# A change to a kernel

A Trainium2 kernel in raw Bass. Each change is traced through the code before it is run; then its result is given, and at the end why.

## The inputs

From the reference program:

~~~python
kernel_name = 'mk_seq_postln_d1_jaxref_r8_73ab13'
~~~

The reference program's inputs, by name, type and shape:

~~~text
L0_attn_x: float32 [2, 1024, 256]
L0_attn_qkv: float32 [256, 768]
L0_attn_o_proj: float32 [256, 256]
L0_attn_gamma: float32 [256]
L0_attn_beta: float32 [256]
L0_ffn_wq: float32 [256, 2048]
L0_ffn_bq: float32 [2048]
L0_ffn_wk: float32 [256, 2048]
L0_ffn_bk: float32 [2048]
L0_ffn_wv: float32 [256, 2048]
L0_ffn_bv: float32 [2048]
L0_ffn_wo: float32 [2048, 256]
L0_ffn_bo: float32 [256]
L0_ffn_ln1_w: float32 [256]
L0_ffn_ln1_b: float32 [256]
L0_ffn_ln2_w: float32 [256]
L0_ffn_ln2_b: float32 [256]
L0_ffn_w_gate: float32 [256, 4]
L0_ffn_we1: float32 [4, 256, 256]
L0_ffn_be1: float32 [4, 256]
L0_ffn_we2: float32 [4, 256, 256]
L0_ffn_be2: float32 [4, 256]
~~~

## The kernel

This version passes the check below. Parts that the changes do not touch are left out, as marked.

~~~python
from contextlib import ExitStack
import numpy as np
import concourse.bass as bass
from concourse import mybir
F32 = mybir.dt.float32
F32R = mybir.dt.float32r
BF16 = mybir.dt.bfloat16
ALU = mybir.AluOpType
ACT = mybir.ActivationFunctionType
AX = mybir.AxisListType
P = 128
BATCH, T, D = 2, 1024, 256
NT = T // P
KD = D // P
HEADS, HD = 16, 128
PAIRS = HEADS // 2
EXPERTS, INNER = 4, 256
EPS = 1e-5
CH = 512
# ... lines 20 to 25 stand in the diff
UNITS = 2 + BATCH * HEADS
LAST = UNITS - 1
HEAD_UNITS = range(2, UNITS)
def batch_of(u):
    return u if u < 2 else (u - 2) // 2 % 2
def pair_of(u):
    return (u - 2) // 4
def half_of(u):
    return u % 2
def unit_of(p, b, h):
    return 2 + 4 * p + 2 * b + h
def values_of(u):
    return u if u < 2 else 2 + (u - 2) // 2
def same_rows_before(u):
    if u in (2, 4):
        return None
    return u - 1 if u % 2 else u - 3
# ... lines 43 to 48 left out
class Event:
    def __init__(self, sem, order, step=1):
        self.sem, self.step, self.signalled = sem, step, 0
        self.place = {key: n for n, key in enumerate(order)}
    def at(self, *key):
        return (self.place[key] + 1) * self.step
    def up(self, *key):
        assert self.place[key] == self.signalled, key
        self.signalled += 1
        return self.step
class Steps:
    def __init__(self, sem):
        self.sem, self.n = sem, 0
    def next(self):
        self.n += 1
        return self.n
def build(nc, A):
    with ExitStack() as ctx:
        def sb(name, shape, dt=F32):
            return ctx.enter_context(nc.sbuf_tensor(name, shape, dt))
        def sem(name):
            return ctx.enter_context(nc.semaphore(name))
        def event(name, order, step=1):
            return Event(sem(name), list(order), step)
        spill = nc.dram_tensor("x1_rows", (BATCH, T, D), F32).ap()
        ps_s = ctx.enter_context(nc.psum_tensor("ps_s", [P, 4, CH], F32))
# ... lines 75 to 83 stand in the diff
        rope = sb("rope", [P, 2, T])
        cos_t, sin_t = rope[:, 0, :], rope[:, 1, :]
        x1_back = rope[:, :, :].rearrange("p a (t d) -> p (a t) d", d=D)
        ln_w = sb("ln_w", [P, 3, KD])
        ln_b = sb("ln_b", [P, 3, KD])
        be1 = sb("be1", [P, EXPERTS, 2])
        w_gate = sb("w_gate", [P, KD, EXPERTS])
        bqk = sb("bqk", [P, 2, HEADS])
        bv = sb("bv", [P, HEADS])
        bo = sb("bo", [P, D])
        bv_sum = sb("bv_sum", [P, D])
        bv_hi = sb("bv_hi", [P, D], F32R)
        bv_lo = sb("bv_lo", [P, D], F32R)
        ones = sb("ones", [P, P], F32R)
        bob = sb("bob", [P, 1, D])
        hT_hi = sb("hT_hi", [P, BATCH, KD, T], F32R)
        hT_lo = sb("hT_lo", [P, BATCH, KD, T], F32R)
        acc = sb("acc", [P, BATCH, NT, D])
        qk_hi = sb("qk_hi", [P, 2, 2, T], F32R)
        qk_lo = sb("qk_lo", [P, 2, 2, T], F32R)
# ... lines 104 to 109 left out
        prob_s = sb("prob_s", [P, 10 * P])
        prob_b = sb("prob_b", [P, 2, T])
# ... lines 112 to 137 left out
        nmax = sb("nmax", [P, 2, NT])
# ... lines 139 to 162 left out
        later = [key for key in ln_tiles if key[0] >= 1]
# ... lines 164 to 170 left out
        x_ld = {key: sem(f"x_ld_{key[0]}{key[1]}") for key in chunks}
# ... lines 172 to 188 left out
        ln_nmr = event("ln_nmr", [key for key in jobs if key[0] >= 5])
        ln_x1 = event("ln_x1", [key for key in jobs if key[0] in (2, 3)])
        rows_dve = event("rows_dve", [key for key in jobs if key[0] in (0, 1, 4)])
        rows_act = event("rows_act", [key for key in jobs if key[0] in (2, 3, 5)])
        rows_end = event("rows_end", [key for key in jobs if key[0] >= END_JOB])
# ... lines 194 to 232 left out
        s_mm = event("s_mm", tiles8)
        max_done = event("max_done", tiles8)
# ... lines 235 to 262 left out
        def flat(x):
            return x.rearrange("p a n -> p (a n)")
# ... lines 265 to 268 left out
        def score_bank(u, i):
            if i < 4:
                return [(i * CH, 0, (i + 1) * P)]
            width = (i + 1) * P // 2
            middle = i % 2 * 2 * CH + CH
            return [(middle - width, 0, width), (middle, width, width)]
        def score_range(i):
            if i < 4:
                return slice(i * CH, i * CH + (i + 1) * P)
            width = (i + 1) * P // 2
            middle = i % 2 * 2 * CH + CH
            return slice(middle - width, middle + width)
        all_scores = ps_s[:, :, :].rearrange("p a n -> p (a n)")
        def probs(i):
            if i < 4:
                first = (0, 1, 3, 6)[i] * P
                return prob_s[:, first:first + (i + 1) * P]
            return prob_b[:, i % 2, 0:(i + 1) * P]
        def transposed(i, j):
            first = 4 * j + (4 if i < 4 else 0)
            return slice(first, first + TG[i][j]), slice(i % 4 * P, (i % 4 + 1) * P)
# ... lines 290 to 293 left out
        def we_dst(m, e, n):
            x = ((qk_hi, qk_lo), (v_hi, v_lo))[m - 1][n]
            whole = x[:, 0].rearrange("p a n -> p (a n)")
            return whole[:, e * CH:(e + 1) * CH]
        def we1_part(n, e, k):
            return flat((qk_hi, qk_lo)[n][:, 0])[:, (2 * e + k) * INNER:(2 * e + k + 1) * INNER]
        def we2_part(n, e, k):
            return (v_hi, v_lo)[n][:, 0, 2 * e + k, :]
        def mid_part(n, u, i):
# ... lines 303 to 305 left out
            return (qk_hi, qk_lo)[n][:, 1, 0, i * CH:(i + 1) * CH]
# ... lines 307 to 318 left out
        def _(pe):
            freed = {"fold": fold_lo, "gate": gate_got, "pv": o_lo, "pvs": acc_done, "wo": acc_done, "mid": gelu_done}
            def take_bank(*use):
                n = len(shared)
                if n >= 2:
                    kind, *key = list(shared)[n - 2]
                    if kind == "q":
                        empty = first_lo if key[0] < 2 else cos_done
# ... lines 327 to 335 left out
                    if empty:
                        pe.wait_ge(empty.sem, empty.at(*key))
                shared[use] = n
                return ps_m[:, n % 2, :]
            def product(out, lhs, rhs, first, last):
                for k, (x, y) in enumerate(((0, 0), (0, 1), (1, 0))):
                    ins = pe.matmul(out, lhs[x], rhs[y], start=first and k == 0, stop=last and k == 2)
                return ins
            def fold_weights():
                pe.wait_ge(w_attn_ld, 16)
                for m in range(3):
                    out = take_bank("fold", m)
                    for d in range(KD):
                        for i in range(KD):
                            last = pe.transpose(out[:, d * D + i * P:d * D + (i + 1) * P],
                                                qkv_st[:, i, m * D + d * P:m * D + (d + 1) * P], ident[:, :])
                    last.then_inc(fold_mm.sem, fold_mm.up(m))
            def fold_products():
                for m, (x, y, ready) in enumerate(((0, 1, 1), (2, 3, 2))):
# ... lines 355 to 358 left out
                    for i in range(KD):
                        for d in range(KD):
                            part = slice(d * D + i * P, d * D + (i + 1) * P)
                            whole = slice(d * D, (d + 1) * D)
                            last = product(out[:, i * D:(i + 1) * D], (pT_hi[:, x, part], pT_lo[:, x, part]),
                                           (pT_hi[:, y, whole], pT_lo[:, y, whole]), d == 0, d == KD - 1)
                    last.then_inc(fold_mm.sem, fold_mm.up(3 + m))
            def fold_biases():
                out = take_bank("fold", 5)
                pe.wait_ge(bias_ld, 48)
                pe.transpose(out[:, 0:3 * HEADS], bias_st[0:3 * HEADS, :],
                             ident[0:3 * HEADS, 0:3 * HEADS]).then_inc(fold_mm.sem, fold_mm.up(5))
            def ln_transpose(job, c):
                ready = rows_event(job)
                pe.wait_ge(ready.sem, ready.at(job, c))
                for k in range(KD):
                    out = take_bank("ln", job, c, k) if job else ps_s[:, KD * c + k, :]
                    for t in range(TC):
                        last = pe.transpose(out[:, t * P:(t + 1) * P], rows[:, t, k * P:(k + 1) * P], ident[:, :])
# ... lines 378 to 381 left out
            def hT(b, k, cols):
                return hT_hi[:, b, k, cols], hT_lo[:, b, k, cols]
            def project_q(u, x):
# ... lines 385 to 387 left out
                if u < 2:
# ... lines 389 to 392 left out
                    for k in range(KD):
                        part = slice(j * P, (j + 1) * P)
                        last = product(out, (wo_hi[:, k, part], wo_lo[:, k, part]), hT(u, k, cols), k == 0, k == KD - 1)
                else:
# ... lines 397 to 403 left out
                    for k in range(KD):
                        last = product(out, (wqk_hi[:, h, j, k, :], wqk_lo[:, h, j, k, :]), hT(b, k, cols), k == 0, k == KD - 1)
                last.then_inc(qk_mm.sem, qk_mm.up(u, x))
            def project_v(s, g):
# ... lines 408 to 417 left out
                for t in range(2):
                    rows_ = slice((2 * g + t) * P, (2 * g + t + 1) * P)
                    for k in range(KD):
                        last = product(out[:, t * D:(t + 1) * D], hT(b, k, rows_), (wv_hi[:, k, :], wv_lo[:, k, :]),
                                       k == 0, k == KD - 1)
                last.then_inc(v_mm.sem, v_mm.up(s, g))
            def scores(u, i):
                if i >= 4:
                    free = (u, (1, 3, 4, 5)[i - 4])
                    pe.wait_ge(exp_done.sem, exp_done.at(*free))
                elif u:
                    pe.wait_ge(exp_done.sem, exp_done.at(u - 1, 6 + i // 2))
                else:
                    pe.wait_ge(ln_f.sem, ln_f.at(0, i // 2, i % 2))
                if i in (0, 4):
                    ready = first_lo if u < 2 else qk_lo_done
                    pe.wait_ge(ready.sem, ready.at(u, 1 if i == 0 else 3))
                s, tile = u % 2, slice(i * P, (i + 1) * P)
# ... lines 436 to 455 stand in the diff
                    m = t_mm.place[u, i, j]
                    if m >= 2:
                        pe.wait_ge(t_lo.sem, m - 1)
                    for k in range(size):
                        part = slice((4 * j + k) * P, (4 * j + k + 1) * P)
                        last = pe.transpose(t_bank(u, i, j)[:, k * P:(k + 1) * P], probs(i)[:, part], ident[:, :])
                    last.then_inc(t_mm.sem, t_mm.up(u, i, j))
            def first_outputs(u, c, g):
                out = take_bank("pvs", u, c, g)
                pe.wait_ge(v_lo_done.sem, v_lo_done.at(u, 2 * c + g))
                for t in range(2):
                    i = 4 * c + 2 * g + t
                    pe.wait_ge(t_lo.sem, t_lo.at(u, i, len(TG[i]) - 1))
                    cols = slice(i % 4 * P, (i % 4 + 1) * P)
                    for j in range(i + 1):
                        slot = j + (4 if c == 0 else 0)
                        last = product(out[:, t * D:(t + 1) * D], (pT_hi[:, slot, cols], pT_lo[:, slot, cols]),
                                       (v_hi[:, u, j, :], v_lo[:, u, j, :]), j == 0, j == i)
                last.then_inc(first_mm.sem, first_mm.up(u, c, g))
            def outputs(u, c):
# ... lines 476 to 479 left out
                tiles = TC * (c + 1)
                for j in range(tiles):
# ... lines 482 to 486 left out
                    last = product(out[:, off:CH], (v_hi[:, s, j, vals], v_lo[:, s, j, vals]),
                                   (pT_hi[:, slot, off:CH], pT_lo[:, slot, off:CH]), j == 0, j == tiles - 1)
                last.then_inc(pv_mm.sem, pv_mm.up(u, c))
            def out_project(u, c, g):
# ... lines 491 to 496 left out
                for t in range(2):
                    tile = slice((2 * g + t) * P, (2 * g + t + 1) * P)
                    last = product(out[:, t * D:(t + 1) * D], (oT_hi[:, tile], oT_lo[:, tile]),
# ... lines 500 to 516 left out
            def expert_in(b, u):
# ... lines 518 to 522 left out
                for i in range(2):
                    out = take_bank("mid", b, 2 * u + i)
                    part = slice(i * P, (i + 1) * P)
                    for k in range(KD):
                        last = product(out, (we1_part(0, e, k)[:, part], we1_part(1, e, k)[:, part]),
                                       hT(b, k, slice(c * CH, (c + 1) * CH)), k == 0, k == KD - 1)
                    last.then_inc(mid_mm.sem, mid_mm.up(b, 2 * u + i))
            def expert_out(b, u):
# ... lines 531 to 534 left out
                for g in range(2):
# ... lines 536 to 538 left out
                    elif n == 0:
                        pe.wait_ge(exp_done.sem, exp_done.at(LAST, NT - 1))
                    for t in range(2):
                        tile = slice((2 * g + t) * P, (2 * g + t + 1) * P)
                        for i in range(2):
                            last = product(ps_s[:, n % 4, t * D:(t + 1) * D],
                                           (mid_part(0, u, i)[:, tile], mid_part(1, u, i)[:, tile]),
                                           (we2_part(0, e, i), we2_part(1, e, i)), i == 0, i == 1)
                    last.then_inc(out_mm.sem, out_mm.up(b, n))
            def unit_0():
                fold_weights()
                ln_transpose(0, 0)
                fold_products()
                fold_biases()
                project_q(0, 0)
                project_q(0, 1)
                ln_transpose(0, 1)
# ... lines 556 to 609 stand in the diff
                transposes(1, 2)
# ... lines 611 to 629 stand in the diff
                first_outputs(1, 1, 0)
# ... lines 631 to 647 stand in the diff
                n = u + 1
# ... lines 649 to 655 stand in the diff
                    project_q(n, 0)
                else:
                    gate_logits(0, 1)
# ... lines 659 to 665 stand in the diff
                    out_project(u - 1, 1, 1)
                if more:
                    project_q(n, 1)
                outputs(u, 0)
                transposes(u, 4)
                if u == 2:
                    ln_transpose(3, 0)
                if more:
# ... lines 674 to 680 stand in the diff
                    bias_row()
                if more:
                    project_q(n, 3)
                else:
                    expert_in(0, 0)
                if v_next < VALUES:
                    project_v(v_next, 2 * half_of(u))
                if u == LAST - 1:
                    ln_transpose(4, 0)
                    gate_logits(0, 0)
# ... lines 691 to 697 stand in the diff
                if more:
# ... lines 699 to 706 stand in the diff
                    ln_transpose(4, 1)
                if not more:
                    expert_in(0, 1)
                outputs(u, 1)
            def experts():
                expert_out(0, 0)
                out_project(LAST, 1, 0)
                out_project(LAST, 1, 1)
                for b in range(BATCH):
                    for u in range(8):
                        if b == 0 and u == 1:
                            ln_transpose(5, 0)
                            gate_logits(1, 0)
                        if b == 0 and u == 4:
                            ln_transpose(5, 1)
                            gate_logits(1, 1)
# ... lines 723 to 735 left out
        def _(act):
# ... lines 737 to 742 left out
            def high_fold(m):
                act.wait_ge(fold_mm.sem, fold_mm.at(m))
                dst = (pT_hi[:, 0, :], pT_hi[:, 1, :], pT_hi[:, 2, :], flat(wo_hi[:, :, :]), flat(wv_hi[:, :, :]))[m]
                act.activation(dst, m_bank("fold", m), ACT.Identity,
                               scale=S1_SCALE if m == 0 else 1.0).then_inc(fold_hi.sem, fold_hi.up(m))
            def ln_affine(job, c):
                m, b = LN_VECTORS[job], job % 2
                for k in range(KD):
# ... lines 751 to 759 left out
                    act.activation(hf[:, k, :], src, ACT.Identity, bias=ln_b[:, m, k:k + 1],
                                   scale=ln_w[:, m, k:k + 1]).then_inc(ln_f.sem, ln_f.up(job, c, k))
                    if job:
                        act.activation(hT_hi[:, b, k, c * CH:(c + 1) * CH], src, ACT.Identity, bias=ln_b[:, m, k:k + 1],
                                       scale=ln_w[:, m, k:k + 1]).then_inc(hT_hi_act.sem, hT_hi_act.up(job, c, k))
            def ln_rows(job, c):
# ... lines 766 to 772 left out
                for t in range(TC):
                    if job in (2, 3):
                        ins = act.activation(rows[:, t, :], acc[:, b, TC * c + t, :], ACT.Identity, bias=zero[:, 0:1],
                                             scale=rstd[:, c, 1, t:t + 1])
                    else:
                        ins = act.activation(rows[:, t, :], acc[:, b, TC * c + t, :], ACT.Identity,
                                             bias=nmr[:, c, t:t + 1], scale=rstd[:, c, 0, t:t + 1])
                ins.then_inc(rows_act.sem, rows_act.up(job, c))
            def end_rows(b, c):
# ... lines 782 to 784 left out
                for t in range(TC):
                    ins = act.activation(out_st[:, TC * c + t, :], acc[:, b, TC * c + t, :], ACT.Identity,
                                         bias=nmr[:, c, t:t + 1], scale=rstd[:, c, 0, t:t + 1])
                ins.then_inc(rows_end.sem, rows_end.up(END_JOB + b, c))
            def high_first(u, x):
                j, c = QK_JC[x]
                act.wait_ge(qk_mm.sem, qk_mm.at(u, x))
                act.activation(qk_hi[:, u, j, c * CH:(c + 1) * CH], m_bank("q", u, x),
                               ACT.Copy).then_inc(first_hi.sem, first_hi.up(u, x))
            def add_bias(u, x):
# ... lines 795 to 800 left out
                act.activation(qb[:, x % 2, :], m_bank("q", u, x), ACT.Identity,
                               bias=bqk[:, j, head_:head_ + 1]).then_inc(qb_done.sem, qb_done.up(u, x))
            def high_qk(u, x):
                j, c = QK_JC[x]
                act.wait_ge(rope_done.sem, rope_done.at(u, x))
                act.activation(qk_hi[:, u % 2, j, c * CH:(c + 1) * CH], qc[:, ring3(u, x), :],
                               ACT.Copy).then_inc(qk_hi_done.sem, qk_hi_done.up(u, x))
            def high_values(s, g):
                act.wait_ge(v_mm.sem, v_mm.at(s, g))
                act.activation(flat(v_hi[:, s % 2, 2 * g:2 * g + 2, :]), m_bank("v", s, g),
                               ACT.Copy).then_inc(v_hi_done.sem, v_hi_done.up(s, g))
            def high_qk_weights(p, h):
# ... lines 813 to 815 left out
                act.activation(wqk_hi[:, h].rearrange("p j k n -> p (j k n)"), wst[:, 0, :], ACT.Copy,
                               scale=ROOT_SCALE).then_inc(wqk_hi_done.sem, wqk_hi_done.up(p, h))
            def high_v_weights(p):
                act.wait_ge(wv_ld.sem, wv_ld.at(p))
                act.wait_ge(v_mm.sem, v_mm.at(2 * p + 1, 3))
                act.activation(flat(wv_hi[:, :, :]), wst[:, 1, :],
                               ACT.Copy).then_inc(wv_hi_done.sem, wv_hi_done.up(p))
            def high_o_weights(p, h):
                act.wait_ge(wo_ld.sem, wo_ld.at(p, h))
                if p:
                    act.wait_ge(wo_mm.sem, wo_mm.at(unit_of(p - 1, 1, h), 1, 1))
                else:
                    act.wait_ge(qk_mm.sem, qk_mm.at(1, 3))
                act.activation(wo_hi[:, h], wo_st[:, :], ACT.Copy).then_inc(wo_hi_done.sem, wo_hi_done.up(p, h))
            def exponent(u, i):
                act.wait_ge(max_done.sem, max_done.at(u, i))
                if i >= 6:
                    act.wait_ge(t_mm.sem, t_mm.at(u, i - 2, 1))
# ... lines 834 to 840 stand in the diff
                    act.wait_ge(t_mm.sem, t_mm.at(u, i, j))
                    slots, cols = transposed(i, j)
                    act.activation(pT_hi[:, slots, cols],
                                   t_bank(u, i, j)[:, 0:size * P].rearrange("p (j q) -> p j q", q=P),
                                   ACT.Copy).then_inc(t_hi.sem, t_hi.up(u, i, j))
            def high_o(u, c):
                act.wait_ge(pv_mm.sem, pv_mm.at(u, c))
                act.activation(oT_hi[:, :], m_bank("pv", u, c), ACT.Copy).then_inc(o_hi.sem, o_hi.up(u, c))
            def high_expert(m, e):
                act.wait_ge(we_ld[e % 2].sem, we_ld[e % 2].at(m, e))
                if e == 0:
                    if m == 2:
                        act.wait_ge(pv_mm.sem, pv_mm.at(LAST - 2, 1))
                    else:
                        act.wait_ge(s_mm.sem, s_mm.at(LAST - 1, NT - 1))
                act.activation(we_dst(m, e, 0), wst[:, e % 2, :], ACT.Copy).then_inc(we_hi.sem, we_hi.up(m, e))
            def gelu_mid(b, n):
# ... lines 858 to 862 left out
                act.activation(gelu[:, n % 2, :], m_bank("mid", b, n), ACT.Gelu,
                               bias=be1[:, n // 2 % EXPERTS, n % 2:n % 2 + 1]).then_inc(gelu_done.sem, gelu_done.up(b, n))
            def high_mid(b, n):
# ... lines 866 to 869 left out
                elif u == 1:
                    act.wait_ge(s_mm.sem, s_mm.at(LAST, NT - 1))
# ... lines 872 to 880 left out
            def gate_exps(b, n):
                act.wait_ge(gate_in.sem, gate_in.at(b, n))
                if n == 0:
                    act.activation(prob4[:, :, :], logit[:, :, :], ACT.Exp).then_inc(gate_exp.sem, gate_exp.up(b, 0))
                else:
                    act.activation(e21[:, :, :], g1[:, :, :], ACT.Exp).then_inc(gate_exp.sem, gate_exp.up(b, 1))
# ... lines 887 to 973 left out
            def head(u):
                n = u + 1
                more, v_next = u < LAST, values_of(u) + 1
# ... lines 977 to 982 left out
                if more:
# ... lines 984 to 993 left out
                if more:
# ... lines 995 to 1005 left out
                if more:
# ... lines 1007 to 1014 left out
                if more:
# ... lines 1016 to 1020 left out
                if more:
# ... lines 1022 to 1031 left out
                if not more:
                    gate_exps(0, 1)
                high_p(u, 6)
                if more:
# ... lines 1036 to 1040 left out
                if more:
# ... lines 1042 to 1083 left out
        def _(dve):
# ... lines 1085 to 1087 left out
            def low_fold(m):
                if m == 5:
                    dve.wait_ge(fold_mm.sem, fold_mm.at(5))
                    src = m_bank("fold", 5)
                    dve.tensor_scalar(flat(bqk[:, :, :]), src[:, 0:2 * HEADS], ROOT_SCALE, None, ALU.mult)
# ... lines 1093 to 1095 left out
                hi = (pT_hi[:, 0, :], pT_hi[:, 1, :], pT_hi[:, 2, :], flat(wo_hi[:, :, :]), flat(wv_hi[:, :, :]))[m]
                lo = (pT_lo[:, 0, :], pT_lo[:, 1, :], pT_lo[:, 2, :], flat(wo_lo[:, :, :]), flat(wv_lo[:, :, :]))[m]
                dve.scalar_tensor_tensor(lo, m_bank("fold", m), S1_SCALE if m == 0 else 1.0, hi.bitcast(F32), ALU.mult,
                                         ALU.subtract).then_inc(fold_lo.sem, fold_lo.up(m))
            def ln_stats(job, c):
# ... lines 1101 to 1116 left out
                last = dve.tensor_scalar(var[:, c, 0, :], mv[:, c, :, 1], EPS, None, ALU.add)
                if job in (2, 3):
# ... lines 1119 to 1121 left out
                    last = dve.tensor_scalar(var[:, c, 1, :], recip[:, c, :], EPS, None, ALU.add)
# ... lines 1123 to 1152 left out
            def low_first(u, x):
# ... lines 1154 to 1156 left out
                dve.tensor_tensor(qk_lo[:, u, j, cols], m_bank("q", u, x), qk_hi[:, u, j, cols].bitcast(F32),
                                  ALU.subtract).then_inc(first_lo.sem, first_lo.up(u, x))
            def rotate(u, x):
# ... lines 1160 to 1167 left out
                dve.scalar_tensor_tensor(qc[:, ring3(u, x), :], m_bank("q", u, x), bqk[:, j, head_:head_ + 1],
                                         cos_t[:, c * CH:(c + 1) * CH], ALU.add,
                                         ALU.mult).then_inc(cos_done.sem, cos_done.up(u, x))
            def low_values(s, g):
                dve.wait_ge(v_hi_done.sem, v_hi_done.at(s, g))
                part = (slice(None), s % 2, slice(2 * g, 2 * g + 2), slice(None))
                dve.tensor_tensor(flat(v_lo[part]), m_bank("v", s, g), flat(v_hi[part]).bitcast(F32),
# ... lines 1175 to 1178 left out
                dve.scalar_tensor_tensor(wqk_lo[:, h].rearrange(whole), wst[:, 0, :], ROOT_SCALE,
                                         wqk_hi[:, h].rearrange(whole).bitcast(F32), ALU.mult,
                                         ALU.subtract).then_inc(wqk_lo_done.sem, wqk_lo_done.up(p, h))
            def add_value_bias(p, h):
                dve.wait_ge(wo_ld.sem, wo_ld.at(p, h))
                scale = bv[:, 2 * p + h:2 * p + h + 1]
                if (p, h) == (0, 0):
                    dve.wait_ge(fold_lo.sem, fold_lo.at(5))
                    ins = dve.tensor_scalar(bv_sum[:, :], wo_st[:, :], scale, None, ALU.mult)
                else:
                    n = bv_added.place[p, h]
                    dve.wait_ge(bv_added.sem, n)
                    ins = dve.scalar_tensor_tensor(bv_sum[:, :], wo_st[:, :], scale, bv_sum[:, :], ALU.mult, ALU.add)
                ins.then_inc(bv_added.sem, bv_added.up(p, h))
            def add_bias_row():
                dve.wait_ge(bob_mm, 1)
                dve.wait_ge(bo_ld, 16)
# ... lines 1196 to 1203 stand in the diff
                    slots, cols = transposed(i, j)
                    dve.tensor_tensor(pT_lo[:, slots, cols],
                                      t_bank(u, i, j)[:, 0:size * P].rearrange("p (j q) -> p j q", q=P),
                                      pT_hi[:, slots, cols].bitcast(F32), ALU.subtract).then_inc(t_lo.sem, t_lo.up(u, i, j))
            def low_o(u, c):
                dve.wait_ge(o_hi.sem, o_hi.at(u, c))
                dve.tensor_tensor(oT_lo[:, :], m_bank("pv", u, c), oT_hi[:, :].bitcast(F32),
                                  ALU.subtract).then_inc(o_lo.sem, o_lo.up(u, c))
            def invert(u, c):
                dve.wait_ge(exp_done.sem, exp_done.at(u, TC * c + TC - 1))
                dve.reciprocal(rinv[:, u % 2, tiles_of(c)], rsum[:, u % 2, tiles_of(c)]).then_inc(
                    rinv_done.sem, rinv_done.up(u, c))
            def accumulate(u, c, g):
                b = batch_of(u)
                if g == 0:
                    dve.wait_ge(rinv_done.sem, rinv_done.at(u, c))
# ... lines 1220 to 1231 left out
                for t in range(2):
                    tile = TC * c + 2 * g + t
                    last = dve.scalar_tensor_tensor(acc[:, b, tile, :], src[:, t * D:(t + 1) * D],
                                                    rinv[:, u % 2, tile:tile + 1], acc[:, b, tile, :], ALU.mult, ALU.add)
# ... lines 1236 to 1240 left out
            def gating_1(b):
                wide = [P, NT, EXPERTS]
                dve.wait_ge(gate_got.sem, gate_got.at(b, 1))
                link(dve.tensor_reduce(g1[:, :, :], logit[:, :, :], AX.X, ALU.max), gate_links)
                dve.tensor_tensor(logit[:, :, :], logit[:, :, :], g1[:, :, :].to_broadcast(wide),
                                  ALU.subtract).then_inc(gate_in.sem, gate_in.up(b, 0))
            def gating_2(b):
                wide = [P, NT, EXPERTS]
                dve.wait_ge(gate_exp.sem, gate_exp.at(b, 0))
                link(dve.tensor_reduce(g2[:, :, :], prob4[:, :, :], AX.X, ALU.add), gate_links)
                link(dve.reciprocal(g3[:, :, :], g2[:, :, :]), gate_links)
                link(dve.tensor_tensor(prob4[:, :, :], prob4[:, :, :], g3[:, :, :].to_broadcast(wide), ALU.mult), gate_links)
                for a in range(EXPERTS):
                    if a:
                        last = dve.tensor_tensor(beats[:, :, 0:a, a], prob4[:, :, a:a + 1].to_broadcast([P, NT, a]),
                                                 prob4[:, :, 0:a], ALU.is_gt)
                    if a + 1 < EXPERTS:
                        last = dve.tensor_tensor(beats[:, :, a + 1:, a],
                                                 prob4[:, :, a:a + 1].to_broadcast([P, NT, EXPERTS - 1 - a]),
                                                 prob4[:, :, a + 1:], ALU.is_ge)
                link(last, gate_links)
                link(dve.tensor_reduce(rank[:, :, :], beats[:, :, :, :], AX.X, ALU.add), gate_links)
# ... lines 1263 to 1265 left out
                dve.tensor_reduce(g4[:, :, :], rank[:, :, :], AX.X, ALU.add)
                link(dve.tensor_reduce(g2[:, :, :], prob4[:, :, :], AX.X, ALU.max), gate_links)
                dve.tensor_tensor(g1[:, :, :], g4[:, :, :], g2[:, :, :], ALU.subtract).then_inc(
                    gate_in.sem, gate_in.up(b, 1))
            def gating_3(b):
                wide = [P, NT, EXPERTS]
                dve.wait_ge(gate_exp.sem, gate_exp.at(b, 1))
                link(dve.tensor_scalar(g2[:, :, :], e21[:, :, :], 1.0, None, ALU.add), gate_links)
# ... lines 1274 to 1277 left out
                dve.tensor_tensor(comb[:, b, :, :], is1[:, :, :], is2[:, :, :], ALU.add).then_inc(gated.sem, gated.up(b))
            def mix(b, u):
# ... lines 1280 to 1285 left out
                for t in range(TC):
                    tile = TC * c + t
                    last = dve.scalar_tensor_tensor(acc[:, b, tile, :], be2[:, e, :], comb[:, b, tile, e:e + 1],
                                                    acc[:, b, tile, :], ALU.mult, ALU.add)
                last.then_inc(bias2.sem, bias2.up(b, u))
                for g in range(2):
# ... lines 1292 to 1295 left out
                    for t in range(2):
                        tile = TC * c + 2 * g + t
                        last = dve.scalar_tensor_tensor(acc[:, b, tile, :], ps_s[:, n % 4, t * D:(t + 1) * D],
                                                        comb[:, b, tile, e:e + 1], acc[:, b, tile, :], ALU.mult, ALU.add)
# ... lines 1300 to 1399 left out
            def head(u):
                n = u + 1
                more, v_next = u < LAST, values_of(u) + 1
# ... lines 1403 to 1412 left out
                if more:
# ... lines 1414 to 1429 left out
                if more:
# ... lines 1431 to 1439 left out
                if more:
# ... lines 1441 to 1451 left out
                if more:
# ... lines 1453 to 1457 left out
                if not more:
                    gating_3(0)
                low_p(u, 6)
                if more:
# ... lines 1462 to 1466 left out
                if more:
# ... lines 1468 to 1502 left out
                        if b == 1 and u == 2:
                            ln_apply(6, 1)
                        if b == 1 and u == 5:
                            ln_stats(7, 0)
                        if b == 1 and u == 6:
                            ln_apply(7, 0)
                        mix(b, u)
                ln_stats(7, 1)
                ln_apply(7, 1)
            dve.wait_ge(const_done, 1)
            unit_0()
            unit_1()
            for u in HEAD_UNITS:
                head(u)
            experts()
        @block.gpsimd
# ... lines 1519 to 1534 stand in the diff
            pool.memset(pT_lo[:, NT - 1, 2 * P:3 * P].bitcast(F32), 0.0).then_inc(const_done, 1)
            def ln_power(job, c):
                pool.wait_ge(ln_var.sem, ln_var.at(job, c))
                if 1 <= job <= END_JOB:
                    ready = rows_event(job - 1)
                    pool.wait_ge(ready.sem, ready.at(job - 1, c))
                elif job > END_JOB:
                    pool.wait_ge(rows_end.sem, rows_end.at(job - 1, c))
                n = 2 if job in (2, 3) else 1
                pool.tensor_tensor(flat(rstd[:, c, 0:n, :]), flat(var[:, c, 0:n, :]), minus_half[:, 0:n * TC],
                                   ALU.pow).then_inc(ln_rstd.sem, ln_rstd.up(job, c))
            def ln_low(job, c):
                b, cols = job % 2, slice(c * CH, (c + 1) * CH)
                for k in range(KD):
                    pool.wait_ge(hT_hi_act.sem, hT_hi_act.at(job, c, k))
                    pool.tensor_tensor(hT_lo[:, b, k, cols], hf[:, k, :], hT_hi[:, b, k, cols].bitcast(F32),
                                       ALU.subtract).then_inc(hT_lo_pool.sem, hT_lo_pool.up(job, c, k))
            def double(b, c):
                pool.wait_ge(rows_dve.sem, rows_dve.at(b, c))
                x = flat(acc[:, b, tiles_of(c), :])
                pool.tensor_tensor(x, x, x, ALU.add).then_inc(doubled.sem, doubled.up(b, c))
            def low_v_weights(p):
                pool.wait_ge(wv_hi_done.sem, wv_hi_done.at(p))
                pool.tensor_tensor(flat(wv_lo[:, :, :]), wst[:, 1, :], flat(wv_hi[:, :, :]).bitcast(F32),
# ... lines 1559 to 1563 left out
            def turn(u, x):
# ... lines 1565 to 1572 left out
                pool.tensor_tensor(qc[:, ring3(u, x), :], qc[:, ring3(u, x), :], qs[:, x % 2, :],
                                   ALU.add).then_inc(rope_done.sem, rope_done.up(u, x))
            def low_qk(u, x):
# ... lines 1576 to 1578 left out
                pool.tensor_tensor(qk_lo[:, u % 2, j, cols], qc[:, ring3(u, x), :], qk_hi[:, u % 2, j, cols].bitcast(F32),
# ... lines 1580 to 1584 left out
            def add_row(b, c):
# ... lines 1586 to 1589 left out
                pool.tensor_tensor(x, x, bob[:, :, :].to_broadcast([P, TC, D]),
                                   ALU.add).then_inc(bob_added.sem, bob_added.up(b, c))
            def add_x1(b, c):
# ... lines 1593 to 1595 left out
                x = flat(acc[:, b, tiles_of(c), :])
                pool.tensor_tensor(x, x, flat(x1_back[:, tiles_of(c), :]),
                                   ALU.add).then_inc(x1_added.sem, x1_added.up(b, c))
# ... lines 1599 to 1633 left out
            def head(u):
                n = u + 1
                more = u < LAST
# ... lines 1637 to 1647 left out
                if more:
# ... lines 1649 to 1651 left out
                if more:
# ... lines 1653 to 1663 left out
                if more:
# ... lines 1665 to 1672 left out
                if more:
# ... lines 1674 to 1716 left out
        def _(sp):
# ... lines 1718 to 1827 left out
            def experts():
# ... lines 1829 to 1832 left out
                sp.dma_start(flat(be2), A["L0_ffn_be2"].rearrange("e n -> (e n)").partition_broadcast(P)).then_inc(be2_ld, 16)
# ... lines 1834 to 1848 left out
def _rope_tables():
    inv = (np.float32(1.0) / np.float32(THETA) ** (np.arange(0, HD, 2, dtype=np.float32) / np.float32(HD))).astype(np.float32)
    angle = np.concatenate([inv, inv])[:, None] * np.arange(T, dtype=np.float32)[None, :]
    sign = np.where(np.arange(HD) < HD // 2, -1.0, 1.0).astype(np.float32)[:, None]
    return np.cos(angle).astype(np.float32), (np.sin(angle) * sign).astype(np.float32)
def kernel(**inputs):
# ... lines 1855 to 1863 left out
    dram["out"] = nc.dram_tensor("out_rows", (BATCH, T, D), F32, kind="ExternalOutput").ap()
# ... lines 1865 to 1867 left out
~~~

## The check

Each version is built for the chip and then run in the instruction-level simulator with its race detector on. The run must end, and the outputs must be finite and agree with the reference within bounds. A version can fail by a data race, a semaphore race, a deadlock, NaN or inf, wrong values, a read of memory that it has not written, or a refusal by the build. The simulator fills memory that was never written with NaN and refuses most reads of bytes that still belong to an earlier tile.

## Change 1, to the kernel above

~~~diff
--- before.py
+++ after.py
@@ -20,6 +20,7 @@
 NC = T // CH
 TC = CH // P
 MASKED = -1e30
+ABOVE_ALL = 3e38
 S1_SCALE = 1.0 / 16.0
 ROOT_SCALE = float(HD ** -0.25)
 THETA = 10000.0
@@ -75,9 +76,7 @@
         ps_t = ctx.enter_context(nc.psum_tensor("ps_t", [P, 2, CH], F32))
         ps_m = ctx.enter_context(nc.psum_tensor("ps_m", [P, 2, CH], F32))
         ident = sb("ident", [P, P])
-        ident_bf = sb("ident_bf", [P, P], BF16)
-        mask = sb("mask", [P, P])
-        mask_bf = sb("mask_bf", [P, P], BF16)
+        causal = sb("causal", [P, T], BF16)
         minus_half = sb("minus_half", [P, 2 * TC])
         zero = sb("zero", [P, 1])
         held = sb("held", [P, 1])
@@ -436,20 +435,15 @@
                 pieces = score_bank(u, i)
                 for first, key, width in pieces:
                     out = all_scores[:, first:first + width]
-                    diagonal = (first, key, width) == pieces[-1]
                     keys = slice(key, key + width)
                     if u < 2:
                         for j in range(KD):
-                            product(out, (qk_hi[:, s, j, tile], qk_lo[:, s, j, tile]), hT(u, j, keys),
-                                    j == 0, j == KD - 1 and not diagonal)
+                            last = product(out, (qk_hi[:, s, j, tile], qk_lo[:, s, j, tile]), hT(u, j, keys),
+                                    j == 0, j == KD - 1)
                     else:
-                        product(out, (qk_hi[:, s, 0, tile], qk_lo[:, s, 0, tile]),
-                                (qk_hi[:, s, 1, keys], qk_lo[:, s, 1, keys]), True, not diagonal)
-            def masks(u, *tiles):
-                for i in tiles:
-                    end = score_range(i).stop
-                    pe.matmul(all_scores[:, end - P:end], ident_bf[:, :], mask_bf[:, :], start=False,
-                              stop=True).then_inc(s_mm.sem, s_mm.up(u, i))
+                        last = product(out, (qk_hi[:, s, 0, tile], qk_lo[:, s, 0, tile]),
+                                       (qk_hi[:, s, 1, keys], qk_lo[:, s, 1, keys]), True, True)
+                last.then_inc(s_mm.sem, s_mm.up(u, i))
             def transposes(u, i):
                 pe.wait_ge(exp_done.sem, exp_done.at(u, i))
                 for j, size in enumerate(TG[i]):
@@ -556,54 +550,41 @@
                 project_v(0, 0)
                 project_v(0, 1)
                 scores(0, 0)
-                masks(0, 0)
                 scores(0, 1)
-                masks(0, 1)
                 project_q(0, 2)
                 project_q(0, 3)
                 scores(0, 2)
-                masks(0, 2)
                 scores(0, 3)
-                masks(0, 3)
                 transposes(0, 0)
                 transposes(0, 1)
                 project_v(0, 2)
                 scores(0, 4)
-                masks(0, 4)
                 transposes(0, 2)
                 transposes(0, 3)
                 project_v(0, 3)
                 first_outputs(0, 0, 0)
                 scores(0, 5)
-                masks(0, 5)
                 ln_transpose(1, 0)
                 first_outputs(0, 0, 1)
                 transposes(0, 4)
                 scores(0, 6)
-                masks(0, 6)
                 transposes(0, 5)
                 ln_transpose(1, 1)
                 scores(0, 7)
-                masks(0, 7)
                 project_q(1, 0)
                 project_q(1, 1)
                 transposes(0, 6)
                 first_outputs(0, 1, 0)
                 project_q(1, 2)
                 scores(1, 0)
-                masks(1, 0)
                 scores(1, 1)
-                masks(1, 1)
                 project_q(1, 3)
                 transposes(0, 7)
                 scores(1, 2)
-                masks(1, 2)
                 scores(1, 3)
-                masks(1, 3)
                 first_outputs(0, 1, 1)
             def unit_1():
                 scores(1, 4)
-                masks(1, 4)
                 transposes(1, 0)
                 transposes(1, 1)
                 project_v(1, 0)
@@ -611,19 +592,16 @@
                 transposes(1, 3)
                 project_v(1, 1)
                 scores(1, 5)
-                masks(1, 5)
                 first_outputs(1, 0, 0)
                 project_v(1, 2)
                 ln_transpose(2, 0)
                 first_outputs(1, 0, 1)
                 transposes(1, 4)
                 scores(1, 6)
-                masks(1, 6)
                 project_v(1, 3)
                 project_q(2, 0)
                 transposes(1, 5)
                 scores(1, 7)
-                masks(1, 7)
                 ln_transpose(2, 1)
                 project_q(2, 1)
                 transposes(1, 6)
@@ -631,17 +609,13 @@
                 project_q(2, 2)
                 project_v(2, 0)
                 scores(2, 0)
-                masks(2, 0)
                 scores(2, 1)
-                masks(2, 1)
                 project_q(2, 3)
                 project_v(2, 1)
                 transposes(1, 7)
                 project_v(2, 2)
                 scores(2, 2)
-                masks(2, 2)
                 scores(2, 3)
-                masks(2, 3)
                 project_v(2, 3)
                 first_outputs(1, 1, 1)
             def head(u):
@@ -649,7 +623,6 @@
                 more, v_next = u < LAST, values_of(u) + 1
                 scores(u, 4)
                 scores(u, 5)
-                masks(u, 4, 5)
                 transposes(u, 0)
                 transposes(u, 1)
                 if more:
@@ -659,7 +632,6 @@
                 if u > 2:
                     out_project(u - 1, 1, 0)
                 scores(u, 6)
-                masks(u, 6)
                 transposes(u, 2)
                 transposes(u, 3)
                 if u > 2:
@@ -674,7 +646,6 @@
                     project_q(n, 2)
                 out_project(u, 0, 0)
                 scores(u, 7)
-                masks(u, 7)
                 transposes(u, 5)
                 out_project(u, 0, 1)
                 if u == LAST - 2:
@@ -691,7 +662,6 @@
                 if more:
                     scores(n, 0)
                     scores(n, 1)
-                    masks(n, 0, 1)
                 transposes(u, 6)
                 if u == 2:
                     ln_transpose(3, 1)
@@ -699,8 +669,6 @@
                     scores(n, 2)
                     scores(n, 3)
                 transposes(u, 7)
-                if more:
-                    masks(n, 2, 3)
                 if v_next < VALUES:
                     project_v(v_next, 2 * half_of(u) + 1)
                 if u == LAST - 1:
@@ -834,7 +802,7 @@
                 elif u:
                     before = (u - 1, i) if i < 4 else (u - 1, i + 2)
                     act.wait_ge(t_mm.sem, t_mm.at(*before, len(TG[before[1]]) - 1))
-                act.activation(probs(i), all_scores[:, score_range(i)], ACT.Exp, bias=nmax[:, u % 2, i:i + 1],
+                act.activation(probs(i), all_scores[:, score_range(i)], ACT.Exp, bias=nmax[:, u % 2, i:i + 1], scale=-1.0,
                                accum_out=rsum[:, u % 2, i:i + 1]).then_inc(exp_done.sem, exp_done.up(u, i))
             def high_p(u, i):
                 for j, size in enumerate(TG[i]):
@@ -1196,8 +1164,9 @@
                 dve.tensor_tensor(bob[:, 0, :], m_bank("bob")[:, 0:D], bo[:, :], ALU.add).then_inc(bob_done, 1)
             def row_max(u, i):
                 dve.wait_ge(s_mm.sem, s_mm.at(u, i))
-                dve.tensor_reduce(nmax[:, u % 2, i:i + 1], all_scores[:, score_range(i)], AX.X, ALU.max,
-                                  negate=True).then_inc(max_done.sem, max_done.up(u, i))
+                s = all_scores[:, score_range(i)]
+                dve.tensor_tensor_reduce(s, s, causal[:, T - (i + 1) * P:T], -1.0, ABOVE_ALL, ALU.add, ALU.min,
+                                         accum_out=nmax[:, u % 2, i:i + 1]).then_inc(max_done.sem, max_done.up(u, i))
             def low_p(u, i):
                 for j, size in enumerate(TG[i]):
                     dve.wait_ge(t_hi.sem, t_hi.at(u, i, j))
@@ -1519,16 +1488,16 @@
         def _(pool):
             pool.memset(ident[:, :], 0.0)
             pool.memset(zero[:, :], 0.0)
-            pool.memset(mask[:, :], 0.0)
+            pool.memset(prob_s[:, 0:P], 0.0)
+            pool.memset(causal[:, :], 0.0)
             pool.memset(minus_half[:, :], -0.5).then_inc(const_done, 1)
             pool.wait_ge(const_done, 1)
             pool.affine_select(out=ident[:, :], in_=ident[:, :], compare_op=ALU.not_equal, fill=1.0,
                                base=0, pattern=[[-1, P]], channel_multiplier=1)
-            pool.affine_select(out=mask[:, :], in_=mask[:, :], compare_op=ALU.is_ge, fill=MASKED,
+            pool.affine_select(out=prob_s[:, 0:P], in_=prob_s[:, 0:P], compare_op=ALU.is_ge, fill=MASKED,
                                base=0, pattern=[[-1, P]], channel_multiplier=1).then_inc(const_done, 1)
             pool.wait_ge(const_done, 2)
-            pool.tensor_copy(ident_bf[:, :], ident[:, :])
-            pool.tensor_copy(mask_bf[:, :], mask[:, :])
+            pool.tensor_copy(causal[:, T - P:T], prob_s[:, 0:P])
             pool.memset(ones[:, :].bitcast(F32), 1.0)
             pool.memset(beats[:, :, :, :], 0.0)
             pool.memset(pT_hi[:, NT - 1, 2 * P:3 * P].bitcast(F32), 0.0)
~~~

### Trace

1. The hunks, in order.
   - `ABOVE_ALL = 3e38` is added.
   - `ident_bf`, `mask` and `mask_bf` go, and `causal` [128, 1024] bf16 comes.
   - `scores` closes every group with stop and increments `s_mm` on its last matmul. `masks` and all its calls are deleted.
   - `exponent` gains `scale=-1.0`.
   - `row_max` becomes `tensor_tensor_reduce`, in place on `all_scores` (`ps_s`), reading `causal` and writing `nmax`.
   - Pool builds the diagonal mask in `prob_s[:, 0:P]` and copies it to `causal[:, T-P:T]`.

2. Space. The removed buffers held 256 + 512 + 256 = 1024 bytes per partition, and `causal` takes 2048. Growth is 1024 bytes. The full total is in omitted lines, so it cannot be formed; growth is small.

3. `s_mm` order. `Event.up` asserts that the key's place equals the count. `scores` calls run (0,0) to (0,7), then (1,0) to (1,3) at the end of `unit_0`, (1,4) to (1,7), (2,0) to (2,3), and in each head 4, 5, 6, 7, then n's 0, 1, 2, 3. The old masks came in the same key order. With step 1, tile (0,0) gives value 1, (2,4) gives 21, and (33,7) gives 272. There is one increment per tile, because `last.then_inc` stands after the pieces loop. For i=4 with two pieces, `last` is the second piece's final matmul. The Trainium skill's TensorE page says matmuls complete in program order, so it covers piece one too.

4. Accumulation groups. Is a group left open or a partial sum lost? For u<2, start holds at j=0, k=0 and stop at j=1, k=2. For heads start and stop are both True in the single `product`. Tile 4: width 320, middle 512, columns 192:512 and 512:832, so banks 0 and 1. Tile 5: 1152:1536 and 1536:1920, banks 2 and 3. Tile 7: 1024:1536 and 1536:2048. Each piece is a closed group in its own bank. DVE's later write does not matter to the next group, whose first matmul has start set and overwrites.

5. Earlier signals and banks. In a head, `row_max(u,4)` may now run while `scores(u,5)` writes. DVE uses banks 0 and 1, PE banks 2 and 3. For the next unit, `row_max(n,0)` uses bank 0 beside `scores(n,1)` in bank 1, and `row_max(n,2)` bank 2 beside `scores(n,3)` in bank 3. `scores(u,6)` waits for `exp_done(u,4)` and `scores(u,7)` for `exp_done(u,5)`. `scores(n,0)` waits for `exp_done(u,6)` and `scores(n,2)` for `exp_done(u,7)`. ACT reads a tile only after its `max_done`, hence after DVE's in-place write. No bank is shared at the same time.

6. Did the late `masks(n, 2, 3)` carry an order over `transposes(u, 7)`? `exponent(n,2)` writes `prob_s[:, 384:768]` and waits on `t_mm` of (u,2) itself. `exponent(n,5)` waits for `t_mm` of (u,7). Tiles 6 and 7 wait for the second transpose group of tiles 4 and 5 in the same unit. `high_p` waits on its own `t_mm`, and `low_p` on `t_hi`. The explicit waits cover these buffers. The expert reuse waits on `s_mm.at(LAST - 1, NT - 1)` and `(LAST, NT - 1)` need all reads of `qk_hi` and `qk_lo` finished, and the last product is that read. Removing matmuls adds no wait, so no new cycle arises either.

7. The arithmetic. Arguments are `-1.0, ABOVE_ALL, ALU.add, ALU.min`. Read as scale, initial value, combine, reduce, the output is -(s + mask) and the accumulator is min(3e38, those), which is -max(s + mask). That is what the old `negate=True` reduction gave. `exponent` computes exp(-1.0 * out + nmax) = exp(s + mask - max). A masked element is about +1e30 in PSUM, finite, and its exponential is 0. Each row keeps its diagonal, so the min is an ordinary score. Whether the builder takes this argument order is not printed, and the Trainium skill does not say.

8. Mask columns. Tile 0 reads `causal[:, 896:1024]`, tile 3 `causal[:, 512:1024]`, tile 7 all 1024. The lengths are 128, 512 and 1024, matching `score_range`; tile 4 has 640 on both sides. The pieces lie next to each other in key order, so the diagonal block is always the final 128 columns. The pattern keeps p - column >= 0 and fills -1e30 above, as before. The bf16 value of -1e30 is finite and the same as `mask_bf` had.

9. Operand legality. One input is PSUM fp32 and the other SBUF bf16. The PSUM page of the Trainium skill permits one PSUM tensor input on VectorE and requires a 4-byte dtype for the write; `s` is fp32. In and out are the same access pattern, so each element is read before its own replacement. A PSUM operand excludes the two-port mode that splits a stream.

10. Who orders `causal` before DVE reads it? DVE's printed preamble waits only for `const_done` 1, while the copy comes after value 2 and the signal is value 3. That looks like a race. DVE does wait for `s_mm.at(0, 0)`, however. In the passing version PE read `mask_bf`, written by the same Pool position, in `masks(0, 0)`. Both `scores` and `masks` are printed whole and hold no constant wait, so PE's wait for value 3 likely lies in omitted lines ahead of `scores(0, 0)`. PE's `s_mm` increment therefore follows it, and DVE inherits the order. Every element of `causal` is written: the memset precedes value 1, and the copy replaces the last 128 columns after Pool has waited for 2.

11. Pool scratch. `prob_s[:, 0:P]` is cleared before value 1, selected before value 2, copied before value 3. ACT's first write there is `exponent(0, 0)`, through `max_done(0,0)`, `s_mm(0,0)` and PE's wait for 3. `transposes(0, 0)` reads it only after `exp_done(0,0)`. Whether an omitted line gives these bytes another early use as a view is not visible.

12. `nmax` reuse. `row_max(u,i)` writes slot u%2, last read by `exponent(u-2,i)`. PE could not reach unit u's scores before `exp_done(u-1, 6)` or later, on ACT's in-order stream, so the old reader has finished.

13. Weighing. No printed line gives a certain fault. The riskiest new access is DVE's read of `causal`, closed by `dve.wait_ge(s_mm.sem, s_mm.at(u, i))` through PE's earlier constant wait. What remains is the reduce call's exact meaning, hidden aliases of `prob_s`, and 1 KiB of growth. The forecast is that the check is passed.

Verdict before the run: it passes the check (chance of passing: 77 in 100).

### Result

The version passed the check. It also gave the right result on a Trainium2 chip.

## Why change 1 passed

A near version produced NaN or inf:

~~~text
NonfiniteError: dt.float32@ps_s_set+1024:[[2048, 128], [1, 1024]]_acted has 8128 nonfinite elements, 6.201171875%
~~~

From that version to this one (the hunks that bear on the fault; 16 others are left out):

~~~diff
--- before.py
+++ after.py
@@ -835,5 +803,5 @@
                     before = (u - 1, i) if i < 4 else (u - 1, i + 2)
                     act.wait_ge(t_mm.sem, t_mm.at(*before, len(TG[before[1]]) - 1))
-                act.activation(probs(i), all_scores[:, score_range(i)], ACT.Exp, bias=nmax[:, u % 2, i:i + 1],
+                act.activation(probs(i), all_scores[:, score_range(i)], ACT.Exp, bias=nmax[:, u % 2, i:i + 1], scale=-1.0,
                                accum_out=rsum[:, u % 2, i:i + 1]).then_inc(exp_done.sem, exp_done.up(u, i))
             def high_p(u, i):
@@ -1197,6 +1165,7 @@
             def row_max(u, i):
                 dve.wait_ge(s_mm.sem, s_mm.at(u, i))
-                (dve.tensor_tensor_reduce(all_scores[:, score_range(i)],all_scores[:, score_range(i)],flat(rope[:,:,:])[:,0:(i+1)*P],-1.0,3.0e38,ALU.add,ALU.min,accum_out=nmax[:, u % 2, i:i + 1])  if i==7 else dve.tensor_reduce(nmax[:, u % 2, i:i + 1], all_scores[:, score_range(i)], AX.X, ALU.max,
-                                  negate=True)).then_inc(max_done.sem, max_done.up(u, i))
+                s = all_scores[:, score_range(i)]
+                dve.tensor_tensor_reduce(s, s, causal[:, T - (i + 1) * P:T], -1.0, ABOVE_ALL, ALU.add, ALU.min,
+                                         accum_out=nmax[:, u % 2, i:i + 1]).then_inc(max_done.sem, max_done.up(u, i))
             def low_p(u, i):
                 for j, size in enumerate(TG[i]):
~~~

The change makes `row_max` write -(s + mask) back into PSUM, so every later reader must undo the sign. The reader is `exponent`, and `scale=-1.0` keeps it right. ACTIVATE computes func(scale * in + bias), as the Trainium skill's ScalarE page says, which gives exp(s + mask - max). A masked element stands at about +1e30 in PSUM, and its exponential is 0.

The near version used the in-place `tensor_tensor_reduce` only for `i==7` and left `exponent` without `scale=-1.0`. PE's `masks` had already added -1e30 above the diagonal. The `-1.0` turned that into about +1e30, and Exp gave inf.

The message fits exactly. Offset 1024 with 1024 columns is `score_range(7)`, 1024:2048. The strict upper triangle of a 128 by 128 block has 128 * 127 / 2 = 8128 elements, which is 6.201171875% of 131072. The name ends in `_acted`, so the fault is at ScalarE's result.

The near version also added `rope` values in place of a mask. The slice `[:,0:(i+1)*P]` for `i==7` is the 1024 columns of `cos_t`; being finite cosines, they are not the source of the inf. The rule comes from the skill page and the code, and the message confirms the place.

The trace in hindsight. The forecast was right. Step 7 decided it: it carried the sign from the reduce through `scale=-1.0` and set masked exponentials to 0. Recounted: `s_mm` reaches 34 * 8 = 272, tile 4 covers 192:832, tile 7 covers 1024:2048, growth is 1024 bytes.

Step 7 left open the argument order of `tensor_tensor_reduce`; the pass and the correct chip result settle it. They also settle the space doubt of step 2 and, for this run, the hidden aliases of `prob_s` in step 11. Step 10 inferred PE's constant wait from left-out lines; the race-free simulator pass agrees with it. Step 13 named the read of `causal` as riskiest, while the near version broke at the sign, which step 7 had already closed.

To carry over. When a fused reduce writes its negated elements back in place, check that the Exp that reads them has scale -1.0 and that the bias has the matching sign; a -1e30 mask otherwise becomes +1e30 and overflows.
